# A change to a kernel

A Trainium2 kernel in raw Bass. Each change is traced through the code before it is run; then its result is given, and at the end why.

## The inputs

From the reference program:

~~~python
kernel_name = 'mk_conv_preact_d4_conv_nchw256_r4_035449'
~~~

The reference program's inputs, by name, type and shape:

~~~text
x: float32 [16, 64, 16, 16]
L0_conv_conv_w: float32 [68, 64]
L0_conv_conv_b: float32 [68]
L0_conv_fw3: float32 [64, 1, 3, 3]
L0_conv_fw5: float32 [64, 1, 5, 5]
L0_conv_fw7: float32 [64, 1, 7, 7]
L0_conv_key_w: float32 [1, 64]
L0_conv_key_b: float32 [1]
L0_conv_v1_w: float32 [4, 64]
L0_conv_v1_b: float32 [4]
L0_conv_ln_w: float32 [4]
L0_conv_ln_b: float32 [4]
L0_conv_v2_w: float32 [64, 4]
L0_conv_v2_b: float32 [64]
L1_conv_dw_w: float32 [64, 1, 3, 3]
L1_conv_dw_b: float32 [64]
L1_conv_om_w: float32 [216, 64]
L1_conv_om_b: float32 [216]
L1_conv_vp_w: float32 [64, 64]
L1_conv_vp_b: float32 [64]
L1_conv_op_w: float32 [64, 64]
L3_conv_alpha: float32 [64, 1, 1]
L3_conv_weight: float32 [64, 64, 3, 3]
~~~

## The kernel

This version passes the check below. Parts that the changes do not touch are left out, as marked.

~~~python
from contextlib import ExitStack
import concourse.bass as bass
from concourse import mybir
F32 = mybir.dt.float32
F16 = mybir.dt.float16
BF16 = mybir.dt.bfloat16
I32 = mybir.dt.int32
ALU = mybir.AluOpType
ACT = mybir.ActivationFunctionType
AX = mybir.AxisListType
B, C, HW, PX = 16, 64, 16, 256
P = 128
FULL = B * C * PX // P
# ... lines 14 to 18 left out
REACH = 16
# ... lines 20 to 22 left out
SX_V1, SX_V2B, SX_DWB, SX_KEY, SX_N = 0, 32, 40, 48, 56
def bass_preact_convs(nc, x, toep3, toep5, toep7, toepd, pw0, pw1, pw2, bias_n, small_x, key_b,
                      row_n, v2_w, alpha, sign_w, out):
    scratch_x2 = nc.dram_tensor("scratch_x2", (B * C * PX,), F32, kind="Internal").ap()
    ctx = ExitStack()
    with ctx:
        def sb(name, cols, dt=F32):
            return ctx.enter_context(nc.sbuf_tensor(name, [P, cols], dt))[:, :]
        def view(t, col, dims, p0=0, n=P):
            row = t.ap[0][0]
            return bass.AP(t.tensor, t.offset + p0 * row + col, [[row, n]] + [list(d) for d in dims])
        def dram(t, off, dims):
            return bass.AP(t.tensor, t.offset + off, [list(d) for d in dims])
        sems = {}
        def sem(name):
            if name not in sems:
                sems[name] = ctx.enter_context(nc.semaphore(name))
            return sems[name]
        xs = sb("xs", FULL)
        ident = sb("ident", P)
# ... lines 43 to 57 left out
        raw0, raw1, raw2 = sb("raw0", 192), sb("raw1", 640), sb("raw2", 128)
        k1 = sb("k1", 2560)
        k2 = sb("k2", 512)
        sN = sb("sN", 13)
        sX = sb("sX", SX_N)
        keyb = sb("keyb", 1)
        rowN = sb("rowN", 12)
        v2raw = sb("v2raw", 8)
# ... lines 66 to 71 left out
        mv = sb("mv", 16)
        rstd = sb("rstd", 8)
        arena = sb("arena", ARENA)
        def cut(lo, n):
# ... lines 76 to 85 stand in the diff
        gN, gX = cut(21504, 1024), cut(28928, FULL)
        v2k, kvk = cut(22400, P), cut(15360, G * P)
        ctxs = [cut(22528, FULL), cut(24576, FULL), cut(26624, FULL)]
        SLOT = PX + HW
        ctx_all = cut(17408, G * SLOT)
        tmp = cut(19584, FULL)
        tmpg = cut(11776, 2 * PX)
# ... lines 93 to 104 left out
        omX = cut(0, 32 * PX)
        vpad = cut(8192, 2560)
        hx = cut(20992, 3 * TAPS * PX)
        hy = cut(27904, 3 * TAPS * PX)
        xh1, xX, dwX = cut(20992, FULL), cut(23040, FULL), cut(25088, FULL)
# ... lines 110 to 112 left out
        ring = [turns[:, 2304 + c * 1024:3328 + c * 1024] for c in range(3)] + [cut(19968, 1024), cut(6912, 1024)]
        RING, SLOTS, ROW, LEAD = len(ring), 25, 5, 2
        A = sb("A", 3 * PX)
        ROWS = (0, 4, 1, 3, 2)
        FOLDS = [(by, dy) for by in ROWS for dy in range(3) if 0 <= by - dy < 3]
        folds = [cut(10752 + c * 2304, 2304) for c in range(4)] + [turns[:, 0:2304]]
        def folded_of(row, dx):
# ... lines 120 to 134 left out
        def maps_of(kind, dy, n=3):
# ... lines 136 to 147 left out
        def slot(s, p0=0, n=P):
# ... lines 149 to 157 left out
        wraw, wsgn = cut(32896, TAPS * 64), sb("wsgn", TAPS * P, BF16)
        HM = cut(14336, 3072).bitcast(F16)
        MH = cut(17408, 3072).bitcast(F16)
        colacc = cut(22528, NODE_BLOCKS * P)
        E = [cut(28672, 2048), cut(30720, 2048), cut(32768, 2048), cut(6144, 2048)]
# ... lines 163 to 169 left out
        o2, far_out = cut(0, 2048), cut(2048, 2048)
        x3S = cut(16384, 2048)
        apad = omN[1][:, 0:1296].bitcast(BF16)
        yout = cut(10240, 2048)
# ... lines 174 to 176 left out
        ps = ctx.enter_context(nc.psum_tensor("ps", [P, 4096], F32))[:, :]
        def bank(b, n=512):
            return ps[:, b * 512:b * 512 + n]
# ... lines 180 to 187 left out
        COL_PIECES = (16, 20, 24, 28, 0, 4, 8, 12)
        CONV_PAIRS, QUADS = 3, 4
        pw_order = [(0, 0), (0, 1), (1, 0), (1, 1), (0, 2), (1, 2)]
# ... lines 191 to 200 stand in the diff
            return view(t, base + nq, [(HW, HW), (slot, 8), (NQ, N4)])
        W = TAPS * PX
        Vd = cut(10752, 4096)
        acc, term = cut(14848, FULL), cut(16896, FULL)
        hxS, hyS, prS = hx[:, 0:W], hy[:, 0:W], hy[:, W:2 * W]
        xprime, wrapped = sb("xprime", 1), sb("wrapped", 1)
        def slow_vector(dve):
# ... lines 208 to 218 left out
            def row_of(t, dy):
                return t[:, 3 * dy * PX:3 * (dy + 1) * PX]
# ... lines 221 to 226 left out
            with dve.Fori(0, HW) as r:
                for dy in range(3):
                    dve.tensor_scalar(row_of(hxS, dy), maps_of(X, dy), xprime[:, 0:1], None, ALU.subtract)
# ... lines 230 to 236 left out
                with dve.Fori(0, HW) as s:
# ... lines 238 to 259 left out
                    for ch in range(8):
                        dve.tensor_tensor(out=term[:, ch * PX:(ch + 1) * PX], in0=Vd[:, bass.ds(s * HW + ch * 2 * PX, PX)],
# ... lines 262 to 267 left out
                for rows in range(2):
                    dve.tensor_copy(view(Vd, rows * PX, [(2 * PX, 8), (1, PX)]), view(ps, 0, [(PX, 8), (1, PX)]))
# ... lines 270 to 272 left out
            for half in (0, 64):
                dve.tensor_scalar(ps[half:half + 64, half * 16:half * 16 + 1024], acc[half:half + 64, 0:1024], 1.0, None,
                                  ALU.mult)
                ins = dve.tensor_scalar(ps[half:half + 64, 1024 - half * 16:2048 - half * 16],
# ... lines 277 to 286 left out
        block = ctx.enter_context(nc.Block())
        def nat(t, c4):
            return dram(t, c4 * 512, [(2048, 8), (65536, 4), (16384, 4), (1, 512)])
        def quad(t, c4):
            return view(t, 0, [(512, 4), (1, 512)], 32 * c4, 32)
        def load_images(eng, c4s, nq):
# ... lines 293 to 338 stand in the diff
                for c4 in range(C4):
                    sp.dma_start(t[32 * c4:32 * c4 + 32, :], dram(bias_n, (c4 ^ (2 * swap)) * 104, [(0, 32), (1, 104)])
                                 ).then_inc(sem("map_bias_in"), 16)
            for half in range(2):
                for c4 in range(2):
                    for sh in range(2):
                        row = (c4 + 2 * sh) * 8 + 4 * (sh ^ half)
                        sp.dma_start(raw2[64 * half + 32 * c4 + 16 * sh:64 * half + 32 * c4 + 16 * sh + 16, :],
                                     dram(pw2, row * 128, [(128, 4), (0, 4), (1, 128)])).then_inc(sem("raw2_in"), 16)
            sp.wait_ge(sem("x2_ready"), 2)
            sp.wait_ge(sem("x2_kept"), 2)
            for c4 in range(C4):
                sp.dma_start(nat(scratch_x2, c4), quad(xs, c4)).then_inc(sem("x2_out"), 16)
            sp.wait_ge(sem("x2_out"), 64)
            sp.dma_start(x2R, dram(scratch_x2, 0, [(64, P), (8192, 32), (1, 64)])).then_inc(sem("x2R_in"), 16)
            sp.wait_ge(sem("HM"), 4)
            sp.wait_ge(sem("MH"), 4)
            for t in (HM, MH):
                sp.dma_start(t[:, 4096:6144], t[:, 0:2048]).then_inc(sem("wrap_in"), 16)
            for i, q in enumerate((2, 3, 0, 1)):
                sp.wait_ge(sem("y_ready"), i + 1)
                sp.dma_start(dram(out, q * 65536, [(PX, P), (32768, 2), (1, PX)]),
                             view(yout, q * 512, [(PX, 2), (1, PX)])).then_inc(sem("y_out"), 16)
            sp.wait_ge(sem("y_out"), 64)
        @block.gpsimd
        def _(pool):
            done = [0]
            def link(ins):
                ins.then_inc(sem("pool_step"), 1)
                done[0] += 1
                pool.wait_ge(sem("pool_step"), done[0])
# ... lines 370 to 373 left out
            link(pool.memset(ident, 0.0))
            v = ident
# ... lines 376 to 379 left out
            for t, w, value in ((mean256, 16, 1.0 / 256), (pair_mean, 2, 0.5)):
                link(pool.memset(t, value))
                v = view(t, 0, [(w, P // w), (1, w)])
                link(pool.affine_select(out=v, in_=v, compare_op=ALU.is_ge, fill=0.0, base=0,
                                        pattern=[[-w, P // w], [0, w]], channel_multiplier=1))
                last = pool.affine_select(out=v, in_=v, compare_op=ALU.is_ge, fill=0.0, base=w - 1,
# ... lines 386 to 405 stand in the diff
                             view(v2raw, 0, [(1, 8), (0, 16)], 0, 32)).then_inc(sem("v2k_ready"), 1)
            for c in range(2):
                for j, o, n in map_runs:
                    last = pool.tensor_tensor(
                        out=view(k1, c * 1280 + 2 * (j // 8) * P + 4 * (j % 8), [(32, 8), (4, n), (1, 4)]),
                        in0=view(raw1, c * 320 + 64 * (o // 8) + o % 8, [(8, 8), (1, n), (0, 4)]),
                        in1=view(fold4, 0, [(0, 8), (0, n), (1, 4)]), op=ALU.mult)
            link(last)
            for kind in (Y, MASK, X):
                for tap in SWAPPED:
                    j, o = place(kind, tap), given(kind, tap)
                    for c in range(2):
                        for half in range(2):
                            last = pool.tensor_tensor(
                                out=view(k1, c * 1280 + 2 * (j // 8) * P + half * 64 + 4 * (j % 8), [(P, 2), (32, 2), (1, 4)]),
                                in0=view(raw1, c * 320 + 64 * (o // 8) + (1 - half) * 16 + o % 8, [(32, 2), (8, 2), (0, 4)]),
# ... lines 422 to 449 left out
            pool.tensor_copy(ident16, ident).then_inc(sem("graph_ready"), 1)
# ... lines 451 to 461 left out
            def mask_hats(hat, dy):
                v = hy[:, hat * W + dy * 3 * PX:hat * W + (dy + 1) * 3 * PX]
                pool.tensor_tensor(out=v, in0=v, in1=maps_of(MASK, dy), op=ALU.mult).then_inc(sem("masked"), 1)
            def fold_rows(*mine):
# ... lines 466 to 468 left out
                for dx in range(3):
                    for i in mine:
                        by, dy = FOLDS[i]
# ... lines 472 to 508 left out
        def _(act):
            def load_table(func):
                act.activation(table_out, eps[:, :], func).then_inc(sem("table"), 1)
            act.dma_start(raw0, dram(pw0, 0, [(192, 32), (0, 4), (1, 192)])).then_inc(sem("raw0_in"), 16)
            load_images(act, (2, 3), 0)
            load_images(act, (2, 3), 1)
            act.wait_ge(sem("ones_ready"), 4)
# ... lines 516 to 563 stand in the diff
            act.activation(kE[64:P, :], kC[0:64, :], ACT.Exp).then_inc(sem("key_exp"), 1)
            act.wait_ge(sem("table"), 2)
            load_table(ACT.Sqrt)
            root(vrs[0:16, :], vmv[0:16, 1:2])
            def add_context(nq):
                act.wait_ge(sem("x1_summed"), nq + 1)
                for c2 in range(C2):
                    act.activation(xs[:, nq * 512 + c2 * PX:nq * 512 + (c2 + 1) * PX], bank(4 + nq)[:, c2 * PX:(c2 + 1) * PX],
                                   ACT.Identity, bias=vaddN[:, (2 * nq + c2) * HW:(2 * nq + c2) * HW + 1]
                                   ).then_inc(sem("x1_ready"), 1)
            act.wait_ge(sem("vadd_turned"), 1)
            for nq in range(3):
                add_context(nq)
# ... lines 577 to 579 left out
            def values(h):
                for s in range(2):
                    act.wait_ge(sem("value_done"), 2 * h + s + 1)
                    act.activation(view(omN[1], h * 1024 + s * PX, [(512, 2), (1, PX)]),
                                   view(bank(s if h else 4 + 2 * s), 0, [(PX, 2), (1, PX)]),
                                   ACT.Identity, bias=sN[:, 11 + s:12 + s]).then_inc(sem("value_bias"), 1)
            values(0)
            act.wait_ge(sem("biasd_ready"), 2)
            for t in range(QUADS):
                act.wait_ge(sem("dw_done"), t + 1)
                for c4hi in range(2):
                    v = c4hi * QUADS + t
                    act.activation(dwX[:, v * PX:(v + 1) * PX], bank(2 * t + c4hi, PX),
                                   ACT.Identity, bias=biasd[:, v:v + 1]).then_inc(sem("dw_bias"), 1)
# ... lines 594 to 598 left out
            def below(t, kind, taps):
                for tap in taps:
                    ins = act.activation(tap_map(t, tap), one_map(kind, tap), ACT.Relu, scale=-1.0,
                                         bias=bias_col(minus_bias, kind, tap))
                return ins
            def above(t, kind, taps):
                for tap in taps:
                    ins = act.activation(tap_map(t[:, 2 * W:3 * W], tap), one_map(kind, tap), ACT.Relu,
                                         bias=bias_col(map_bias, kind, tap))
                return ins
            def size_of(t, kind, taps):
                for tap in taps:
                    act.activation(tap_map(t, tap), one_map(kind, tap), ACT.Abs,
                                   bias=bias_col(map_bias, kind, tap)).then_inc(sem("sizes"), 1)
# ... lines 613 to 622 left out
            def row_y(dy, first, second):
                taps = range(3 * dy, 3 * dy + 3)
                first(hy, Y, taps).then_inc(sem("hats_y"), 1)
# ... lines 626 to 628 left out
                rest_of_one(hy1, sizes_y, dy).then_inc(sem("hats_y"), 1)
# ... lines 630 to 633 left out
            def rest_of_x(dy):
                rest_of_one(hx1, hx1, dy).then_inc(sem("hats_x"), 1)
# ... lines 636 to 656 left out
            act.activation(beyond[:, 0:W], hx1, ACT.Relu, scale=-1.0, accum_out=over[:, 1:2]).then_inc(sem("over"), 1)
            def keep_nodes(q):
                if q >= 2:
                    act.wait_ge(sem("xx"), q + 1)
                act.activation(view(XT, q * 512, [(256, 2), (64, C4), (1, 64)]), nodes(ps, q), ACT.Relu).then_inc(sem("xt"), 1)
            def keep_sum(s):
                act.wait_ge(sem("sum_moments"), 2 * s + 2)
                act.activation(view(xs, s * PX, [(512, 2), (1, PX)]), view(bank(4 + s), 0, [(PX, 2), (1, PX)]),
                               ACT.Copy).then_inc(sem("x2_kept"), 1)
# ... lines 666 to 672 left out
            for j in range(2):
                act.activation(view(xh2, j * 512, [(PX, 2), (1, PX)]), view(bank(4), j * PX, [(512, 2), (1, PX)]), ACT.Identity,
                               bias=shift2[:, j:j + 1], scale=rstd[:, j:j + 1]).then_inc(sem("xhat2"), 1)
# ... lines 676 to 686 left out
            for q in range(4):
                act.wait_ge(sem("xx"), q + 1)
                act.activation(view(hm, q * 1536, [(192, 8), (128, 2), (1, 64)]), view(xx, q * 512, [(64, 8), (0, 2), (1, 64)]),
                               ACT.Copy).then_inc(sem("h_half"), 1)
                if q in (1, 2):
                    keep_nodes(q + 1)
            for q in range(3):
                act.wait_ge(sem("turn_done"), 2 * q + 1)
                act.activation(view(HM, q * P, [(4 * P, 8), (1, P)]), view(turned(q, 0), 0, [(P, 8), (1, P)]),
                               ACT.Copy).then_inc(sem("HM"), 1)
# ... lines 697 to 706 left out
            for t in range(2):
                for i in range(REACH):
# ... lines 709 to 712 left out
                    c, row = i * P, REACH * (1 - t) + i
                    act.activation(far_out[:, c:c + P], ps[:, c:c + P], ACT.Exp, scale=0.5 / SPLIT ** 2,
                                   accum_out=row16[:, row:row + 1]).then_inc(sem("far_exp"), 1)
                if t == 0:
                    act.wait_ge(sem("simii"), 1)
                    act.activation(dexp, simii, ACT.Exp, scale=0.5 / SPLIT ** 2, bias=half[:, :]).then_inc(sem("dexp"), 1)
            act.wait_ge(sem("table"), 3)
            load_table(ACT.Sqrt)
            for h in (1, 0):
                root(rstd[:, 4 * h:4 * h + 4], pvar[:, 4 * h:4 * h + 4])
                act.wait_ge(sem("apad"), 8 - 4 * h)
                act.activation(x3S[:, 1024 * h:1024 * h + 1024], x3_bank(h, 1024), ACT.Copy).then_inc(sem("x3_kept"), 1)
        @block.vector
        def _(dve):
            done = [0]
            def link(ins):
                ins.then_inc(sem("dve_step"), 1)
                done[0] += 1
                dve.wait_ge(sem("dve_step"), done[0])
# ... lines 732 to 741 left out
            def group_norm(dst, ready, before, first=0, n=NQ, meanwhile=None):
                images = range(first, first + n)
# ... lines 744 to 750 left out
                inverse_root(rstd[:, first:first + n], meanwhile=meanwhile)
                for q in images:
                    dve.tensor_scalar(dst[:, q * 512:(q + 1) * 512], xs[:, q * 512:(q + 1) * 512], mv[:, 2 * q:2 * q + 1],
                                      rstd[:, q:q + 1], ALU.subtract, ALU.mult).then_inc(sem(ready), 1)
# ... lines 755 to 758 left out
            dve.memset(keyb, 0.0).then_inc(sem("keyb_zero"), 1)
            dve.wait_ge(sem("ident_ready"), 1)
            dve.tensor_reduce(fold4, view(ident, 0, [(1, 4), (4, 32)]), AX.X, ALU.add).then_inc(sem("fold_ready"), 1)
            dve.tensor_reduce(fold16, view(ident, 0, [(1, 16), (16, 8)]), AX.X, ALU.add).then_inc(sem("fold_ready"), 1)
            dve.tensor_reduce(group_of[0:32, :], view(ident, 0, [(4, 8), (1, 4)], 0, 32), AX.X, ALU.add).then_inc(sem("fold_ready"), 1)
# ... lines 764 to 777 stand in the diff
            dve.tensor_scalar(mask4, mask4, 256.0, None, ALU.mult).then_inc(sem("mask_ready"), 1)
# ... lines 779 to 817 stand in the diff
                dve.wait_ge(sem("ctx_summed"), max(1, ctx_sums(m)))
            def global_gated(h):
                dve.wait_ge(sem("glob_done"), 1)
                link(dve.tensor_tensor(out=view(tmp, h * 1024, [(PX, 4), (HW, HW), (1, HW)]),
                                       in0=view(bank(0), h * 64, [(HW, 4), (0, HW), (1, HW)]),
                                       in1=view(gX, 3 * PX, [(0, 4), (HW, HW), (1, HW)]), op=ALU.mult))
            def global_added(h):
                link(dve.tensor_tensor(out=view(tmp, h * 1024, [(PX, 4), (1, PX)]),
                                       in0=view(ctx_all, 4 * h * SLOT, [(SLOT, 4), (1, PX)]),
                                       in1=view(tmp, h * 1024, [(PX, 4), (1, PX)]), op=ALU.add))
            def turned_back(nq):
                dve.transpose(to_rows_in(ctxs[0], nq), cols(tmp, 0, PX, nq)).then_inc(sem("ctx_turned"), 1)
# ... lines 830 to 833 left out
            dve.wait_ge(sem("small_in"), 48)
            link(dve.tensor_tensor(out=view(kC, 0, [(HW, HW), (1, HW)]), in0=view(gX, 3 * PX, [(HW, HW), (1, HW)]),
                                   in1=view(bank(1), 0, [(0, HW), (1, HW)]), op=ALU.mult))
            link(dve.scalar_tensor_tensor(out=kS, in0=bank(7, PX), scalar=keyb[:, 0:1], in1=kC, op0=ALU.add, op1=ALU.add))
# ... lines 838 to 841 left out
            dve.tensor_scalar(diag[0:16, :], ident[0:16, 0:16], gmax[0:16, 0:1], None, ALU.mult).then_inc(sem("max_diag"), 1)
# ... lines 843 to 854 left out
            link(dve.scalar_tensor_tensor(out=vrow[0:16, :], in0=view(bank(2), 128, [(1, 4)], 0, 16),
                                          scalar=rden[0:16, 0:1], in1=rowN[0:16, 0:4], op0=ALU.mult, op1=ALU.add))
# ... lines 857 to 860 left out
            link(dve.tensor_tensor(out=vrow[0:16, :], in0=vrow[0:16, :], in1=rowN[0:16, 4:8], op=ALU.mult))
            link(dve.tensor_tensor(out=vrow[0:16, :], in0=vrow[0:16, :], in1=rowN[0:16, 8:12], op=ALU.add))
            dve.tensor_scalar(view(vwide, 0, [(4, 8), (1, 4)], 0, 16), view(vrow, 0, [(0, 8), (1, 4)], 0, 16), 0.0, None,
                              ALU.max).then_inc(sem("v1_relu"), 1)
            turned_back(2)
            dve.wait_ge(sem("v1_turned"), 1)
            dve.tensor_tensor(out=view(vdiag, 0, [(HW, 8), (1, HW)], 0, 32), in0=view(group_of, 0, [(1, 8), (0, HW)], 0, 32),
                              in1=view(bank(2), 320, [(0, 8), (1, HW)], 0, 32), op=ALU.mult).then_inc(sem("vdiag"), 1)
            turned_back(3)
            dve.wait_ge(sem("v2_done"), 1)
            link(dve.tensor_tensor(out=view(vadd, 0, [(HW, 8), (1, HW)]), in0=view(bank(3), 128, [(HW, 8), (1, HW)]),
                                   in1=view(sX, SX_V2B, [(1, 8), (0, HW)]), op=ALU.add))
            dve.transpose(view(vaddN, 0, [(2 * HW, NQ), (HW, C2), (1, HW)]),
                          view(vadd, 0, [(1, NQ), (HW, 8), (NQ, N4)])).then_inc(sem("vadd_turned"), 1)
            for h in range(2):
                group_norm(xh1, "xhat1", lambda q: dve.wait_ge(sem("x1_ready"), 2 * q + 2), 2 * h, 2)
            dve.wait_ge(sem("xhat1"), 4)
            for nq in range(NQ):
                dve.transpose(cols(xX, 0, PX, nq), to_rows_in(xh1, nq)).then_inc(sem("xX_turned"), 1)
# ... lines 880 to 890 left out
            for swap, t in enumerate(bias_rows):
                ins = dve.scalar_tensor_tensor(out=view(map_bias, 32 * swap, [(8, 4), (1, 8)]),
                                               in0=view(minus_bias, 32 * swap, [(8, 4), (1, 8)]), scalar=second[:, 0:1],
# ... lines 894 to 903 stand in the diff
            dve.wait_ge(sem("vpad_zero"), 1)
            turn_values(0)
            turn_values(1)
            dve.wait_ge(sem("dw_bias"), G)
            for nq in range(NQ):
                dve.transpose(to_rows_in(dN, nq), cols(dwX, 0, PX, nq)).then_inc(sem("dN_ready"), 1)
            turn_values(2)
            turn_values(3)
            def turn_maps(js, h):
                for nq in (2 * h, 2 * h + 1):
                    dve.wait_ge(sem("maps_done"), 4 * js + 2 * h + 2)
                    b = maps_bank(js, h, 0)
                    dve.transpose(cols(omX, 8 * js * PX, PX, nq), view(bank(b), (nq % 2) * PX, [(HW, HW), (512, C2), (1, HW)])
# ... lines 917 to 930 left out
            for p in range(SLOTS):
# ... lines 932 to 939 left out
                for hh in range(2):
# ... lines 941 to 943 left out
                    dve.tensor_tensor(out=view(ring[m % RING], 0, [(512, 2), (PX, 2), (1, PX)]),
                                      in0=view(vpad, 2 * hh * 320 + by * HW, [(4 * 320, 2), (320, 2), (1, PX)]),
                                      in1=view(slot(p), 0, [(0, 2), (0, 2), (1, PX)]), op=ALU.mult).then_inc(sem("window_prod"), 1)
# ... lines 947 to 952 left out
            for nq in range(NQ):
                dve.transpose(to_rows_in(oN, nq), cols(ps, 0, PX, nq)).then_inc(sem("window_turned"), 1)
# ... lines 955 to 1006 left out
            def keep_turned(dst, q, which, done):
                dve.wait_ge(sem("turn_done"), 2 * q + which + 1)
                dve.tensor_copy(view(dst, q * P, [(4 * P, 8), (1, P)]),
                                view(turned(q, which), 0, [(P, 8), (1, P)])).then_inc(sem(done), 1)
# ... lines 1011 to 1034 left out
            def add_wrapped(i):
                k, high = i % 4, NODE_BLOCKS - 1 - i
                parts = ((i + 1, 1, high), (0, high + 1, REACH - 1 - high)) if high else ((8, 9, 7), (0, 1, 8))
# ... lines 1038 to 1110 left out
        def _(pe):
            def pointwise(dst, w, nset, s, src, h, ready, begun=False):
                for c2 in range(C2):
                    ins = pe.matmul(dst, w[:, (c2 * nset + s) * P:(c2 * nset + s + 1) * P],
# ... lines 1115 to 1130 stand in the diff
            def key_values(t):
# ... lines 1132 to 1138 stand in the diff
            warmed = [0]
            def warm_up(n, b=7):
                for _ in range(n):
                    ins = pe.matmul(bank(b, P), ident, ident, start=True, stop=True)
# ... lines 1143 to 1146 left out
            pe.wait_ge(sem("k0_ready"), 1)
            for h, s in pw_order:
                pe.wait_ge(sem("xhat0"), 2 * h + 2)
                pointwise(bank(3 * h + s), k0, 3, s, xh, h, "l0_pw")
# ... lines 1151 to 1159 stand in the diff
                    pe.wait_ge(sem("l0_pw_bias"), 6)
                need = max(0, m - CONV_PAIRS + 1)
                if l:
# ... lines 1163 to 1170 stand in the diff
            key_values(QUADS - 2)
            pe.wait_ge(sem("gelu"), 12)
            pe.wait_ge(sem("means_ready"), 2)
            pe.wait_ge(sem("rows3"), QUADS)
            pe.matmul(bank(0, P), mean256, view(ctx_all, PX, [(SLOT, G), (1, HW)]), start=True, stop=True).then_inc(sem("glob_done"), 1)
            key_values(QUADS - 1).then_inc(sem("kv_done"), 1)
            pe.wait_ge(sem("rowsums"), 1)
            pe.matmul(bank(1, HW), mean256, rowsums, start=True, stop=True).then_inc(sem("kvg_done"), 1)
            pe.wait_ge(sem("kmax"), 1)
            pe.transpose(view(bank(2), 0, [(1, 64)], 0, 16), kmax[0:64, :], ident[0:64, 0:64]).then_inc(sem("kmax_turned"), 1)
            pe.wait_ge(sem("max_diag"), 1)
            pe.wait_ge(sem("ones_ready"), 4)
# ... lines 1183 to 1189 stand in the diff
            residual(1, xs, True)
            pe.wait_ge(sem("v1_rows"), 2)
            pe.matmul(view(bank(2), 128, [(1, 4)], 0, 16), Fy[64:P, :], view(mean256, 64, [(HW, 4)], 64, 64), start=True, stop=True)
            pe.matmul(view(bank(2), 256, [(1, 1)], 0, 16), Ey[64:P, :], view(mean256, 64, [(1, 1)], 64, 64), start=True,
# ... lines 1194 to 1199 stand in the diff
            pe.transpose(view(bank(2), 320, [(1, HW)], 0, 32), vwide[0:16, :], ident[0:16, 0:16]).then_inc(sem("v1_turned"), 1)
            pe.wait_ge(sem("ctx_turned"), 2)
            residual(1, ctxs[0], False)
# ... lines 1203 to 1205 left out
            for nq in range(2, NQ):
                pe.wait_ge(sem("ctx_turned"), nq + 1)
                residual(nq, ctxs[0], False)
# ... lines 1209 to 1212 left out
            pe.wait_ge(sem("k1_ready"), 2)
            pe.wait_ge(sem("xhat1"), 2)
            pe.wait_ge(sem("x1_ready"), 6)
# ... lines 1216 to 1226 stand in the diff
            def accumulate(p, hh):
                bx = p % ROW
                pe.wait_ge(sem("window_prod"), 2 * p + hh + 1)
                w = ident if bx == 2 else shift[bx]
# ... lines 1231 to 1237 left out
            def add_term(s, i, swapped, n):
                lists = terms(s, False), terms(s, True)
                j = 1 - i if swapped else i
                f, col = lists[swapped][n]
                mine, other = len(lists[swapped]), len(lists[not swapped])
                bx = s % ROW
                w = ident if bx == 2 else shift[4 - bx]
                return pe.matmul(slot(s, 64 * j, 64), view(w, 64 * i, [(1, 64)], 64 * i, 64),
# ... lines 1246 to 1248 left out
            def build_slots(t):
                if t + 1 == 0:
                    pe.wait_ge(sem("fold_first"), 1)
                elif t + 1 < SLOTS and t + 1 >= ROW and (t + 1) % ROW < 3:
                    row, dx = divmod(t + 1, ROW)
                    pe.wait_ge(sem("folded"), folded_of(row, dx))
# ... lines 1255 to 1304 left out
            for nq in range(NQ):
                pe.wait_ge(sem("xhat2"), nq + 1)
# ... lines 1307 to 1332 left out
            def span(i, k, edges):
                if not isinstance(i, int) or i >= 2:
                    pe.wait_ge(sem("exp_done"), i - 1)
                b0 = (k % 2) * 4
# ... lines 1337 to 1430 left out
def lay_out(np, a):
# ... lines 1432 to 1460 left out
    w0, b0 = rows(a["L0_conv_conv_w"]), a["L0_conv_conv_b"]
    pw0 = np.concatenate([outs(w0[..., :64]), gates(w0[..., 64:])], axis=2)
    om, vp = rows(a["L1_conv_om_w"]), rows(a["L1_conv_vp_w"])
    pw1 = np.concatenate([groups(maps(om), 27), groups(vp.reshape(32, 2, 8, 8), 8)], axis=2)
    op = a["L1_conv_op_w"].reshape(64, 4, 2, 8).transpose(1, 3, 2, 0).reshape(32, 2, 64)
    bias = np.concatenate([outs(b0[:64]), gates(b0[64:]), groups(maps(a["L1_conv_om_b"]), 27),
# ... lines 1467 to 1479 left out
~~~

## The check

Each version is built for the chip and then run in the instruction-level simulator with its race detector on. The run must end, and the outputs must be finite and agree with the reference within bounds. A version can fail by a data race, a semaphore race, a deadlock, NaN or inf, wrong values, a read of memory that it has not written, or a refusal by the build. The simulator fills memory that was never written with NaN and refuses most reads of bytes that still belong to an earlier tile.

## Change 1, to the kernel above

~~~diff
--- before.py
+++ after.py
@@ -76,10 +76,11 @@
             assert lo + n <= ARENA
             return arena[:, lo:lo + n]
         wt3, wt5, wt7, wtd = cut(0, 1536), cut(3072, 2560), cut(8192, 3584), cut(30976, 1536)
-        band3, band5, band7, bandd = cut(1536, 384), cut(1920, 640), cut(5632, 896), cut(32512, 384)
+        band5 = cut(1920, 640)
         mask4 = sb("mask4", 4)
-        turn0, bias0 = sb("turn0", 192), sb("bias0", 2)
-        rawv, biasd_in, biasd = sb("rawv", 128), sb("biasd_in", 16), sb("biasd", 8)
+        turned_x, key_v1 = sb("turned_x", 2 * SX_N), sb("key_v1", 40)
+        rows_back = sb("rows_back", P)
+        rawv, biasd = sb("rawv", 128), sb("biasd", 8)
         k0 = cut(34048, 768)
         xh = cut(15360, FULL)
         tN, tX = cut(17408, FULL), cut(19456, FULL)
@@ -191,10 +192,14 @@
         conv_order = [(l, i - l) for i in range(QUADS + 2) for l in range(3) if 0 <= i - l < QUADS]
         def ctx_sums(m):
             return sum(l > 0 for l, g in conv_order[:m + 1])
-        swapped_rows = [(64 * gp + 32 * c4lo + 16 * c4hi, 16 * c4hi + 8 * c4lo + gp)
+        turned_rows = [(64 * gp + 32 * c4lo + 16 * c4hi, 16 * c4hi + 8 * c4lo + 4 * gp)
                         for gp in range(2) for c4lo in range(2) for c4hi in range(2)]
-        def pair_of(ctx, l, t):
-            return view(ctx, 2 * t * PX, [(PX, 2), (1, PX)]) if l != 1 else view(ctx, t * PX, [(QUADS * PX, 2), (1, PX)])
+        def pair_of(ctx, t):
+            return view(ctx, t * PX, [(QUADS * PX, 2), (1, PX)])
+        def weights_in_place(wt, k):
+            return lambda slot, row, i: view(wt, slot * k + row, [(8 * k, 64)], 64 * i, 64)
+        def weights_spread(wt, k):
+            return lambda slot, row, i: view(wt, (slot * k + row) * 64, [(1, 64)], 64 * i, 64)
         def to_rows_in(t, nq):
             return view(t, nq * 512, [(HW, HW), (PX, C2), (1, HW)])
         def cols(t, base, slot, nq):
@@ -293,46 +298,46 @@
             for c4 in c4s:
                 eng.dma_start(view(xs, nq * 512, [(1, 512)], 32 * c4, 32),
                               dram(x, c4 * 512 + nq * 16384, [(2048, 8), (65536, 4), (1, 512)])).then_inc(sem(f"x_in{nq}"), 16)
-        def bands(eng, dst, src, k, done):
+        def bands(eng, wt, src, k, done):
             w = 128 * k
-            eng.dma_start(dst, dram(src, 0, [(w, P), (1, w)])).then_inc(sem(done), 16)
-        def spread(eng, wt, band, k, ready):
-            for b in range(4):
-                ins = eng.tensor_scalar(view(wt, 16 * b, [(1, HW), (64, 8 * k)]), view(band, 0, [(8 * k, HW), (1, 8 * k)]),
-                                        mask4[:, b:b + 1], None, ALU.mult)
-            ins.then_inc(sem(ready), 1)
-        swapped_parts = [(gp, c4hi, b) for gp in range(2) for c4hi in range(2) for b in range(4)]
-        WT7_ACT = 12
-        def spread_swapped(eng, wt, band, k, ready, parts):
-            for gp, c4hi, b in parts:
-                eng.tensor_scalar(view(wt, c4hi * 4 * k * 64 + 16 * b, [(1, HW), (64 * k, 4), (64, k)], 64 * gp, 64),
-                                  view(band, gp * k, [(8 * k, HW), (2 * k, 4), (1, k)], 64 * c4hi, 64),
-                                  mask4[64 * c4hi:64 * c4hi + 64, b:b + 1], None, ALU.mult).then_inc(sem(ready), 1)
+            for ch in range(8):
+                eng.dma_start(view(wt, (ch % 4) * w, [(1, w)], 16 * ch, 16), dram(src, ch * HW * w, [(w, HW), (1, w)])
+                              ).then_inc(sem(done), 16)
+        turned_parts = [(gp, c4hi, b) for gp in range(2) for c4hi in range(2) for b in range(4)]
+        WT5_ACT = 8
+        def band5_part(gp, c4hi, b):
+            return (view(wt5, c4hi * 20 * 64 + 16 * b, [(1, HW), (64, 20)], 64 * gp, 64),
+                    view(band5, gp * 20, [(40, HW), (1, 20)], 64 * c4hi, 64), mask4[64 * c4hi:64 * c4hi + 64, b:b + 1])
         @block.sync
         def _(sp):
             load_images(sp, (0, 1), 0)
             load_images(sp, (0, 1), 1)
-            bands(sp, band3, toep3, 3, "band3_in")
             load_images(sp, (0, 1), 2)
             load_images(sp, (0, 1), 3)
-            bands(sp, band7, toep7, 7, "band7_in")
+            sp.dma_start(band5, dram(toep5, 0, [(640, P), (1, 640)])).then_inc(sem("band5_in"), 16)
             sp.dma_start(sN, dram(bias_n, 0, [(13, 32), (0, 4), (1, 13)])).then_inc(sem("bias_in"), 16)
-            for p, row in swapped_rows:
-                sp.dma_start(view(bias0, 0, [(1, 2)], p, 16),
-                             dram(bias_n, row * 13, [(2 * 13, 4), (0, 4), (1, 2)])).then_inc(sem("bias0_in"), 16)
-            bands(sp, band5, toep5, 5, "band5_in")
-            bands(sp, bandd, toepd, 3, "bandd_in")
+            sp.wait_ge(sem("wt_zero"), 1)
+            bands(sp, wt3, toep3, 3, "wt3_in")
+            sp.wait_ge(sem("wt_zero"), 2)
+            bands(sp, wt7, toep7, 7, "wt7_in")
+            sp.dma_start(sX, dram(small_x, 0, [(SX_N, 8), (0, 16), (1, SX_N)])).then_inc(sem("smallx_in"), 16)
+            sp.wait_ge(sem("keyb_zero"), 1)
+            sp.dma_start(keyb[0:64, :], dram(key_b, 0, [(0, 64), (1, 1)])).then_inc(sem("small_in"), 16)
+            sp.dma_start(rowN[0:16, :], dram(row_n, 0, [(0, 16), (1, 12)])).then_inc(sem("small_in"), 16)
+            sp.dma_start(v2raw[0:32, :], dram(v2_w, 0, [(8, 8), (64, 4), (1, 8)])).then_inc(sem("small_in"), 16)
             for gp in range(2):
                 for c4hi in range(2):
-                    sp.dma_start(view(biasd_in, 8 * c4hi, [(1, 8)], 64 * gp, 64),
-                                 dram(small_x, SX_DWB + 4 * c4hi * SX_N, [(SX_N, 4), (0, 16), (1, 8)])
-                                 ).then_inc(sem("biasd_in"), 16)
-            for p, row in swapped_rows:
-                sp.dma_start(raw1[p:p + 16, :], dram(pw1, row * 640, [(2 * 640, 4), (0, 4), (1, 640)])
+                    sp.dma_start(view(turned_x, SX_N * c4hi, [(1, SX_N)], 64 * gp, 64),
+                                 dram(small_x, 4 * c4hi * SX_N, [(SX_N, 4), (0, 16), (1, SX_N)])
+                                 ).then_inc(sem("turned_in"), 16)
+            for p, row in turned_rows:
+                sp.dma_start(raw1[p:p + 16, :], dram(pw1, row * 640, [(640, 4), (0, 4), (1, 640)])
                              ).then_inc(sem("raw1_in"), 16)
             for c in range(2):
                 sp.dma_start(rawv[:, 64 * c:64 * c + 64],
                              dram(pw1, 256 + 320 * c, [(640, 32), (0, 4), (1, 64)])).then_inc(sem("rawv_in"), 16)
+            sp.wait_ge(sem("wt_zero"), 3)
+            bands(sp, wtd, toepd, 3, "wtd_in")
             sp.dma_start(alphaT[:, :], dram(alpha, 0, [(0, 2), (1, 64)])).then_inc(sem("l3_in"), 16)
             sp.dma_start(wraw, dram(sign_w, 0, [(0, 2), (576, 64), (1, 576)])).then_inc(sem("l3_in"), 16)
             for swap, t in enumerate(bias_rows):
@@ -386,20 +391,27 @@
                                           pattern=[[w, P // w], [0, w]], channel_multiplier=-1)
                 last.then_inc(sem("means_ready"), 1)
                 pool.wait_ge(sem("means_ready"), 1 if w == 16 else 2)
+                for wt in ((wt3, wt7) if w == 16 else (wtd,)):
+                    pool.memset(wt, 0.0).then_inc(sem("wt_zero"), 1)
             pool.wait_ge(sem("fold_ready"), 3)
-            pool.wait_ge(sem("wt7_late"), 16 - WT7_ACT)
             pool.wait_ge(sem("raw1_in"), 128)
             pool.wait_ge(sem("rawv_in"), 32)
             for c in range(2):
                 pool.tensor_tensor(out=view(k1, c * 1280 + 1024, [(4, 64), (1, 4)]), in0=view(rawv, c * 64, [(1, 64), (0, 4)]),
                                    in1=view(fold4, 0, [(0, 64), (1, 4)]), op=ALU.mult).then_inc(sem("k1_ready"), 1)
-            pool.wait_ge(sem("smallx_in"), 16)
+            pool.wait_ge(sem("turned_in"), 64)
+            pool.wait_ge(sem("k1_ready"), 2)
+            for gp in range(2):
+                link(pool.tensor_copy(view(key_v1, 0, [(4, 2), (1, 4)], 64 * gp, 64),
+                                      view(turned_x, SX_KEY + 4 * gp, [(SX_N, 2), (1, 4)], 64 * gp, 64)))
+                link(pool.tensor_copy(view(key_v1, 8, [(16, 2), (1, 16)], 64 * gp, 64),
+                                      view(turned_x, SX_V1 + 16 * gp, [(SX_N, 2), (1, 16)], 64 * gp, 64)))
             pool.wait_ge(sem("l0_pw"), 6)
             same_x = view(fold16, 0, [(0, 8), (0, 4), (1, HW)])
             pool.tensor_tensor(out=view(kvk, 0, [(P, 8), (HW, 4), (1, HW)]), in0=same_x,
-                               in1=view(sX, SX_KEY, [(1, 8), (0, 4), (0, HW)]), op=ALU.mult).then_inc(sem("kvk_ready"), 1)
+                               in1=view(key_v1, 0, [(1, 8), (0, 4), (0, HW)]), op=ALU.mult).then_inc(sem("kvk_ready"), 1)
             pool.tensor_tensor(out=view(kvk, 64, [(P, 8), (HW, 4), (1, HW)]), in0=same_x,
-                               in1=view(sX, SX_V1, [(4, 8), (1, 4), (0, HW)]), op=ALU.mult).then_inc(sem("kvk_ready"), 1)
+                               in1=view(key_v1, 8, [(4, 8), (1, 4), (0, HW)]), op=ALU.mult).then_inc(sem("kvk_ready"), 1)
             pool.wait_ge(sem("small_in"), 48)
             pool.wait_ge(sem("g_turned"), 4)
             pool.tensor_copy(view(v2k, 0, [(16, 8), (1, 16)], 0, 32),
@@ -516,48 +528,33 @@
             load_table(ACT.Sqrt)
             load_images(act, (2, 3), 2)
             load_images(act, (2, 3), 3)
-            act.dma_start(sX, dram(small_x, 0, [(SX_N, 8), (0, 16), (1, SX_N)])).then_inc(sem("smallx_in"), 16)
-            act.wait_ge(sem("keyb_zero"), 1)
-            act.dma_start(keyb[0:64, :], dram(key_b, 0, [(0, 64), (1, 1)])).then_inc(sem("small_in"), 16)
-            act.dma_start(rowN[0:16, :], dram(row_n, 0, [(0, 16), (1, 12)])).then_inc(sem("small_in"), 16)
-            act.dma_start(v2raw[0:32, :], dram(v2_w, 0, [(8, 8), (64, 4), (1, 8)])).then_inc(sem("small_in"), 16)
             roots = [0]
             def root(dst, src, add_eps=True):
                 roots[0] += 1
                 act.wait_ge(sem("root_asked"), roots[0])
                 act.activation(dst, src, ACT.Sqrt, bias=eps[0:dst.shape[0], :] if add_eps else 0.0).then_inc(sem("root_given"), 1)
             spreads = [0]
-            def spread_wt7(n):
-                for gp, c4hi, b in swapped_parts[spreads[0]:spreads[0] + n]:
-                    act.activation(view(wt7, c4hi * 28 * 64 + 16 * b, [(1, HW), (7 * 64, 4), (64, 7)], 64 * gp, 64),
-                                   view(band7, gp * 7, [(56, HW), (14, 4), (1, 7)], 64 * c4hi, 64), ACT.Copy,
-                                   scale=mask4[64 * c4hi:64 * c4hi + 64, b:b + 1]).then_inc(sem("wt7_ready"), 1)
+            def spread_wt5(n):
+                for part in turned_parts[spreads[0]:spreads[0] + n]:
+                    dst, src, mask = band5_part(*part)
+                    act.activation(dst, src, ACT.Copy, scale=mask).then_inc(sem("wt5_ready"), 1)
                 spreads[0] += n
             root(rstd[:, 0:2], view(mv, 1, [(2, 2)]))
-            act.wait_ge(sem("mask_ready"), 1)
-            act.wait_ge(sem("band7_in"), 16)
-            spread_wt7(3)
             root(rstd[:, 2:4], view(mv, 5, [(2, 2)]))
             act.wait_ge(sem("bias_in"), 16)
-            act.wait_ge(sem("bias0_in"), 128)
+            act.wait_ge(sem("mask_ready"), 1)
             for i, (h, s) in enumerate(pw_order):
                 act.wait_ge(sem("l0_pw"), i + 1)
                 o = view(tN, h * 1024 + s * PX, [(512, 2), (1, PX)]) if s < 2 else view(gN, h * 512, [(PX, 2), (1, PX)])
                 act.activation(o, view(bank(3 * h + s), 0, [(PX, 2), (1, PX)]), ACT.Identity,
-                               bias=bias0[:, s:s + 1] if s < 2 else sN[:, s:s + 1]).then_inc(sem("l0_pw_bias"), 1)
-                spread_wt7(1)
+                               bias=sN[:, s:s + 1]).then_inc(sem("l0_pw_bias"), 1)
+                if i == 0:
+                    act.wait_ge(sem("band5_in"), 16)
+                spread_wt5((1, 1, 1, 2, 2, 1)[i])
             for m, (l, t) in enumerate(conv_order):
                 act.wait_ge(sem("conv_done"), m + 1)
-                act.activation(pair_of(ctxs[l], l, t), view(ps, 1024 * (m % CONV_PAIRS), [(512, 2), (1, PX)]),
+                act.activation(pair_of(ctxs[l], t), view(ps, 1024 * (m % CONV_PAIRS), [(512, 2), (1, PX)]),
                                ACT.Gelu).then_inc(sem("gelu"), 1)
-                if 1 <= m < 3:
-                    spread_wt7((0, 2, 1)[m])
-                if m == 6:
-                    act.wait_ge(sem("bandd_in"), 16)
-                if 6 <= m < 10:
-                    b = m - 6
-                    act.activation(view(wtd, 16 * b, [(1, HW), (64, 24)]), view(bandd, 0, [(24, HW), (1, 24)]), ACT.Copy,
-                                   scale=mask4[:, b:b + 1]).then_inc(sem("wtd_ready"), 1)
             act.wait_ge(sem("table"), 1)
             load_table(ACT.Exp)
             act.wait_ge(sem("key_centred"), 1)
@@ -764,14 +761,12 @@
             dve.wait_ge(sem("fold_ready"), 3)
             link(dve.tensor_reduce(fourths, view(ident, HW, [(32, C4), (1, HW)]), AX.X, ALU.add))
             dve.tensor_reduce(second, fourths, AX.X, ALU.add).then_inc(sem("second_ready"), 1)
+            for c4hi in range(2):
+                for gp in range(2):
+                    dve.tensor_copy(view(rows_back, 64 * c4hi + 16 * gp, [(32, 2), (4, 4), (1, 4)]),
+                                    view(ident, 64 * gp + 16 * c4hi, [(32, 2), (4, 4), (1, 4)])).then_inc(sem("rows_back"), 1)
             dve.wait_ge(sem("raw0_in"), 16)
-            for c in range(2):
-                for s in range(2):
-                    for gp in range(2):
-                        dve.tensor_copy(view(turn0, c * 96 + s * 32 + gp * 16, [(8, 2), (4, 2), (1, 4)]),
-                                        view(raw0, c * 96 + s * 32 + gp, [(8, 2), (16, 2), (2, 4)]))
-            link(dve.tensor_copy(view(turn0, 64, [(96, 2), (1, 32)]), view(raw0, 64, [(96, 2), (1, 32)])))
-            dve.tensor_tensor(out=view(k0, 0, [(4, 192), (1, 4)]), in0=view(turn0, 0, [(1, 192), (0, 4)]),
+            dve.tensor_tensor(out=view(k0, 0, [(4, 192), (1, 4)]), in0=view(raw0, 0, [(1, 192), (0, 4)]),
                               in1=view(fold4, 0, [(0, 192), (1, 4)]), op=ALU.mult).then_inc(sem("k0_ready"), 1)
             dve.wait_ge(sem("means_ready"), 1)
             link(dve.tensor_tensor(out=mask4, in0=view(mean256, 0, [(HW, 4)]), in1=view(mean256, 64, [(HW, 4)]), op=ALU.add))
@@ -779,39 +774,37 @@
             dve.wait_ge(sem("mask_ready"), 1)
             for h in range(2):
                 group_norm(xh, "xhat0", lambda q: dve.wait_ge(sem(f"x_in{q}"), 64), 2 * h, 2)
-                dve.wait_ge(sem("band3_in"), 16)
-                spread_swapped(dve, wt3, band3, 3, "wt3_ready", swapped_parts[8 * h:8 * h + 8])
+            dve.wait_ge(sem("band5_in"), 16)
             for h in range(2):
+                for part in turned_parts[WT5_ACT + 4 * h:WT5_ACT + 4 * h + 4]:
+                    to, src, mask = band5_part(*part)
+                    dve.tensor_scalar(to, src, mask, None, ALU.mult).then_inc(sem("wt5_ready"), 1)
                 dve.wait_ge(sem("l0_pw_bias"), 2 * h + 2)
                 for nq in (2 * h, 2 * h + 1):
                     dve.transpose(cols(tX, 0, PX, nq), to_rows_in(tN, nq)).then_inc(sem("t_turned"), 1)
-            dve.wait_ge(sem("band5_in"), 16)
-            spread(dve, wt5, band5, 5, "wt5_ready")
-            dve.wait_ge(sem("band7_in"), 16)
-            spread_swapped(dve, wt7, band7, 7, "wt7_late", swapped_parts[WT7_ACT:])
             dve.wait_ge(sem("l0_pw_bias"), 6)
             for nq in range(NQ):
                 dve.transpose(cols(gX, 0, PX, nq), view(gN, nq * PX, [(HW, HW), (0, C2), (1, HW)])).then_inc(sem("g_turned"), 1)
             dve.wait_ge(sem("g_turned"), 4)
             dve.wait_ge(sem("t_turned"), 4)
             for m, (l, t) in enumerate(conv_order):
-                dst = view(ctx_all, 2 * t * SLOT, [(SLOT, 2), (1, PX)])
-                pair, gated = pair_of(ctxs[l], l, t), view(tmpg, 0, [(PX, 2), (1, PX)])
+                dst = view(ctx_all, t * SLOT, [(QUADS * SLOT, 2), (1, PX)])
+                pair, gated = pair_of(ctxs[l], t), view(tmpg, 0, [(PX, 2), (1, PX)])
                 gate = view(gX, l * PX, [(0, 2), (1, PX)])
                 dve.wait_ge(sem("gelu"), m + 1)
                 if l == 0:
                     link(dve.tensor_tensor(out=dst, in0=pair, in1=gate, op=ALU.mult))
                     continue
                 if l == 1:
-                    for gp, c4hi in ((0, 0), (0, 1), (1, 0), (1, 1)):
-                        v = c4hi * QUADS + t
-                        ins = dve.tensor_tensor(out=tmpg[64 * c4hi:64 * c4hi + 64, gp * PX:(gp + 1) * PX],
-                                                in0=ctxs[1][64 * gp:64 * gp + 64, v * PX:(v + 1) * PX],
-                                                in1=gX[64 * gp:64 * gp + 64, PX:2 * PX], op=ALU.mult)
+                    for c4hi, gp in ((0, 0), (0, 1), (1, 0), (1, 1)):
+                        v = gp * QUADS + t
+                        ins = dve.tensor_tensor(out=tmpg[64 * gp:64 * gp + 64, c4hi * PX:(c4hi + 1) * PX],
+                                                in0=ctxs[1][64 * c4hi:64 * c4hi + 64, v * PX:(v + 1) * PX],
+                                                in1=gX[64 * c4hi:64 * c4hi + 64, PX:2 * PX], op=ALU.mult)
                     link(ins)
                 else:
-                    dve.tensor_reduce(view(ctx_all, 2 * t * SLOT + PX, [(SLOT, 2), (1, HW)]),
-                                      view(ctxs[2], 2 * t * PX, [(PX, 2), (1, HW), (HW, HW)]),
+                    dve.tensor_reduce(view(ctx_all, t * SLOT + PX, [(QUADS * SLOT, 2), (1, HW)]),
+                                      view(ctxs[2], t * PX, [(QUADS * PX, 2), (1, HW), (HW, HW)]),
                                       AX.X, ALU.add).then_inc(sem("rows3"), 1)
                     link(dve.tensor_tensor(out=gated, in0=pair, in1=gate, op=ALU.mult))
                 dve.tensor_tensor(out=dst, in0=dst, in1=gated, op=ALU.add).then_inc(sem("ctx_summed"), 1)
@@ -894,10 +887,10 @@
                                                in1=view(t, 3, [(2, 4), (13, 8)]), op0=ALU.mult, op1=ALU.add)
             link(ins)
             dve.tensor_scalar(minus_bias, map_bias, -1.0, None, ALU.mult).then_inc(sem("map_bias"), 1)
-            dve.wait_ge(sem("biasd_in"), 64)
+            dve.wait_ge(sem("turned_in"), 64)
             for gp in range(2):
                 dve.tensor_copy(view(biasd, 0, [(4, 2), (1, 4)], 64 * gp, 64),
-                                view(biasd_in, gp, [(8, 2), (2, 4)], 64 * gp, 64)).then_inc(sem("biasd_ready"), 1)
+                                view(turned_x, SX_DWB + 4 * gp, [(SX_N, 2), (1, 4)], 64 * gp, 64)).then_inc(sem("biasd_ready"), 1)
             def turn_values(nq):
                 dve.wait_ge(sem("value_bias"), 2 + 2 * (nq // 2))
                 dve.transpose(cols(vpad, 2 * HW, 20 * HW, nq), to_rows_in(omN[1], nq)).then_inc(sem("v0_ready"), 1)
@@ -1115,16 +1108,16 @@
                                     view(src, h * 1024 + c2 * PX, [(512, 2), (1, PX)]), start=(c2 == 0 and not begun),
                                     stop=(c2 == 1))
                 ins.then_inc(sem(ready), 1)
-            def depthwise(b0, wt, k, src, t, swapped, ready):
+            def depthwise(b0, weights, k, src, t, ready):
                 r = k // 2
                 rows = [0] + [d for d in range(-r, r + 1) if d]
                 for n, dy in enumerate(rows):
                     y0, y1 = max(0, -dy), HW - max(0, dy)
                     for i in range(2):
                         for j in range(2):
-                            slot = j * QUADS + t if swapped else 2 * t + j
+                            slot = j * QUADS + t
                             ins = pe.matmul(view(bank(b0 + i), y0 * HW, [(1, (y1 - y0) * HW)], 64 * j, 64),
-                                            view(wt, (slot * k + dy + r) * 64, [(1, 64)], 64 * i, 64),
+                                            weights(slot, dy + r, i),
                                             view(src, slot * PX + (y0 + dy) * HW, [(1, (y1 - y0) * HW)], 64 * i, 64),
                                             start=(n == 0), stop=(n == k - 1))
                 ins.then_inc(sem(ready), 1)
@@ -1132,7 +1125,7 @@
                 pe.wait_ge(sem("rows3"), t + 1)
                 pe.wait_ge(sem("ctx_summed"), ctx_sums(conv_order.index((2, t))))
                 pe.wait_ge(sem("kvk_ready"), 2)
-                for g in (2 * t, 2 * t + 1):
+                for g in (t, QUADS + t):
                     ins = pe.matmul(bank(7, SLOT), kvk[:, g * P:(g + 1) * P], ctx_all[:, g * SLOT:(g + 1) * SLOT],
                                     start=(g == 0), stop=(g == G - 1))
                 return ins
@@ -1151,9 +1144,7 @@
             pe.wait_ge(sem("t_turned"), 4)
             for m, (l, t) in enumerate(conv_order):
                 if t == 0:
-                    pe.wait_ge(sem(("wt3_ready", "wt5_ready", "wt7_ready")[l]), (16, 1, WT7_ACT)[l])
-                    if l == 2:
-                        pe.wait_ge(sem("wt7_late"), 16 - WT7_ACT)
+                    pe.wait_ge(sem(("wt3_in", "wt5_ready", "wt7_in")[l]), (128, 16, 128)[l])
                 if m == 0:
                     pe.wait_ge(sem("l0_pw_bias"), 4)
                 elif m == 1:
@@ -1163,8 +1154,8 @@
                     need = max(need, conv_order.index((l - 1, t)) + 1)
                 if need:
                     pe.wait_ge(sem("gelu"), need)
-                depthwise(2 * (m % CONV_PAIRS), (wt3, wt5, wt7)[l], (3, 5, 7)[l], (tX, ctxs[0], ctxs[1])[l], t, l != 1,
-                          "conv_done")
+                weights = (weights_in_place(wt3, 3), weights_spread(wt5, 5), weights_in_place(wt7, 7))[l]
+                depthwise(2 * (m % CONV_PAIRS), weights, (3, 5, 7)[l], (tX, ctxs[0], ctxs[1])[l], t, "conv_done")
                 if l == 2 and t > 1:
                     key_values(t - 2)
             warm_up(14, 6)
@@ -1183,7 +1174,8 @@
             pe.matmul(view(bank(3), 0, [(1, 16)], 0, 64), ones[0:16, 0:64], diag[0:16, :], start=True,
                       stop=True).then_inc(sem("max_spread"), 1)
             def residual(nq, src, first):
-                ins = pe.matmul(bank(4 + nq), ident, src[:, nq * 512:(nq + 1) * 512], start=first, stop=not first)
+                ins = pe.matmul(bank(4 + nq), ident if first else rows_back, src[:, nq * 512:(nq + 1) * 512],
+                                start=first, stop=not first)
                 if not first:
                     ins.then_inc(sem("x1_summed"), 1)
             residual(0, xs, True)
@@ -1194,6 +1186,7 @@
                       stop=True).then_inc(sem("v1_done"), 1)
             residual(2, xs, True)
             residual(3, xs, True)
+            pe.wait_ge(sem("rows_back"), 4)
             pe.wait_ge(sem("ctx_turned"), 1)
             residual(0, ctxs[0], False)
             pe.wait_ge(sem("v1_relu"), 1)
@@ -1216,11 +1209,11 @@
             values(0)
             pe.wait_ge(sem("x1_ready"), 8)
             pe.wait_ge(sem("xX_turned"), 4)
-            pe.wait_ge(sem("wtd_ready"), 4)
+            pe.wait_ge(sem("wtd_in"), 128)
             for t in range(QUADS):
                 if t == 2:
                     pe.wait_ge(sem("value_bias"), 2)
-                depthwise(2 * t, wtd, 3, xX, t, False, "dw_done")
+                depthwise(2 * t, weights_in_place(wtd, 3), 3, xX, t, "dw_done")
             pe.wait_ge(sem("dw_bias"), 2)
             values(1)
             pe.wait_ge(sem("dw_bias"), G)
~~~

### Trace

1. Hunks in order.
   - Arena cuts: `band3`, `band7`, `bandd`, `turn0`, `bias0` and `biasd_in` go. `turned_x` (112 columns), `key_v1` (40) and `rows_back` (128) come in. Net growth is 70 floats a partition, 280 bytes.
   - Helpers: `turned_rows`, `pair_of`, and two weight-view builders.
   - `bands` writes straight into `wt3`, `wt7` and `wtd`. `band5` is still spread.
   - Sync queue: takes over the loads of `sX`, `keyb`, `rowN` and `v2raw`, with new waits on `wt_zero` and `keyb_zero`.
   - Pool: zeroes the three weight tiles, builds `key_v1`, and drops its waits on `wt7_late` and `smallx_in`.
   - Scalar: spreads 8 parts of `wt5`, and uses `sN` for all L0 biases.
   - Vector: builds `rows_back`, spreads 8 parts of `wt5`, and uses new slot orders.
   - Tensor: new slot and weight addressing, `rows_back` in `residual`, new weight waits.

2. In-place weights. `view(wt, (ch % 4) * w, [(1, w)], 16 * ch, 16)` with k=3 has w=384. ch=0 fills partitions 0-15, columns 0-383. ch=5 fills 80-95, columns 384-767. ch=7 fills 112-127, columns 1152-1535. `wt3` has 1536 columns, so it fits, and k=7 ends at 3584. The read `slot * k + row, [(8 * k, 64)]` ends at 7*3+2+24*63=1535. Output column 16*b+xo reads the old band's column xo*8k+slot*k+row. The rest of each half is zero from the memset, so the block diagonal is intact.

3. Zero, load, read. Pool increments `wt_zero` for `wt3`, `wt7`, `wtd` in that order, and sync waits for 1, 2, 3. Each tile gets 8 DMAs x 16 = 128, and the tensor queue waits for `wt3_in` 128, `wt7_in` 128 and `wtd_in` 128. `gX` ends at 28928+2048=30976, where `wtd` begins, so the early memset does not touch it. Cuts on left-out lines cannot be checked.

4. Can the new sync waits deadlock? All images on that queue precede them. `wt_zero` needs pool constants only, and `keyb_zero` is an early vector memset. Neither waits on a later sync load in printed lines.

5. `wt5`. Scalar issues 1+1+1+2+2+1=8 parts, vector issues `turned_parts[8:12]` and `[12:16]`, total 16, equal to the tensor wait. Every part follows `band5_in` on its engine except scalar's first: `if i == 0: act.wait_ge(...)` stands before `spread_wt5`, so that one is covered too. Each (gp, c4hi) has 4 b x 16 x 20 = 1280 columns, all of its quarter.

6. Do the channel orders compose? `tX` is natural: partition 16*ch+x, slot c8. `slot = j * QUADS + t` reads half i and writes bank b0+i at partition 64*j. `pair_of` stores it at slot 4*i+t, so conv3 output has halves exchanged. Conv5 reads slot 4j+t in half i, which needs band half j, slots 4i+t. `band5_part(i, j, b)` takes partitions 64*j and columns i*20. Match. Its output is natural again, so in-place `wt7` is right, and conv7 output is turned.

7. Conv dependencies. Conv (1,0) reads slots 0 and 4, written by gelu (0,0), index 0, need 1. A middle trip (2,1) reads slots 1 and 5 of `ctxs[1]`, written by (1,1). The last, (2,3), reads 3 and 7 from (1,3). The waits cover these.

8. Gated sums. For l=1, `tmpg[64*gp, c4hi]` takes `ctxs[1][64*c4hi, gp*4+t]`, which turns natural into the order of `dst`. Both SBUF inputs start at 64*c4hi, one quadrant. For l=0 and 2 the source is already turned.

9. Key values. `(t, QUADS + t)` runs 0,4,1,5,2,6,3,7: start at g=0, stop at g=7. `key_v1[64*gp, 4*c4hi+t]` comes from row 4*c4hi+chlo, key column 4*gp+t, the channel `ctx_all` holds there. V1 columns 8+16*c4hi take `SX_V1+16*gp`, ending at 39. The copies are linked and `turned_in` reaches 4*16=64.

10. Residual. After the back transpose the partition is 64gp+32c4lo+16c4hi+4t+n4. `rows_back` column 64c4hi+32c4lo+16gp+4t+n4 copies the identity column of that partition, which restores natural order. Four increments, wait 4. L0 input now stays natural, so dropping `turn0` and `bias0` agrees. `dN` is turned with c8=4gp+t, matching `raw1` rows and `biasd` from `SX_DWB + 4 * gp`.

11. Removed wait on `smallx_in`. Old chain: the `sX` load, `pool.wait_ge(sem("smallx_in"), 16)`, later the pool copy with `v2k_ready`, the v2 matmul, `v2_done`, and the vector instruction. Does a reader of `sX` remain? Yes: `in1=view(sX, SX_V2B, [(1, 8), (0, HW)])` in the `vadd` instruction. Directly before it stands only `dve.wait_ge(sem("v2_done"), 1)`.

12. Is the load ordered some other way? Sync issues `sX` with `smallx_in`, then three `small_in` loads and four `turned_in` loads. Vector waits `small_in` 48 and pool waits `turned_in` 64, both other DMAs' counts. The Trainium skill's page "DMA: Bandwidth & Descriptors" says completion is not FIFO per issuing engine, and that only the full count shows a transfer's data landed. The later waits therefore do not order the `sX` write before the `vadd` read. No printed line of the new version waits for `smallx_in`. Left-out vector lines (830-833, 838-841, 843-854, 857-860) could hold such a wait. The printed style places a wait beside its first use, and none is there.

13. Other removed waits. `bias0_in`, `biasd_in`, `band3_in`, `band7_in` and `bandd_in` lost their readers too. `wt7_late` guarded weights now covered by `wt7_in`. `keyb`, `rowN` and `v2raw` keep `small_in` 48, and the `keyb` load still follows `keyb_zero` on sync.

14. Weighing. Layout, counts and space hold up, and values would come out right since the `sX` load is issued long before its use. The one open place is the `sX` load against the `vadd` read, whose only visible ordering was the deleted pool wait. A data race is the forecast, with doubt left by the hidden vector lines.

Verdict before the run: it fails with a data race (chance of passing: 42 in 100).

### Result

The version failed with a semaphore race.

~~~text
SemaphoreRace: The program ends on core 0 but no engine of the core is ordered after these semaphore increments. Wait for each on core 0 before the program ends (a plain Pool drain also waits for Pool's own DMAs):
  semaphore $109 smallx_in: SP (I-80) (incremented it to 16)
~~~

## Trying a fix

Steps 11 and 12 found it: `smallx_in`, the message's $109, raised to 16 by SP at I-80, has no waiter since the pool's wait went. The repair supplies one before the `vadd` read of `sX`; on vector it orders that reader directly.

~~~diff
--- before.py
+++ after.py
@@ -862,4 +862,5 @@
             turned_back(3)
             dve.wait_ge(sem("v2_done"), 1)
+            dve.wait_ge(sem("smallx_in"), 16)
             link(dve.tensor_tensor(out=view(vadd, 0, [(HW, 8), (1, HW)]), in0=view(bank(3), 128, [(HW, 8), (1, HW)]),
                                    in1=view(sX, SX_V2B, [(1, 8), (0, HW)]), op=ALU.add))
~~~

One load raises `smallx_in` by 16, so the wait for 16 covers that whole load, orders the `vadd` read after it and gives the increment an engine ordered behind it. The load waits only for `wt_zero` and earlier sync work, so no cycle is visible and no space is added. The remaining risk is a wrong value that the first message hid; the traced layouts make that the smaller chance. Chance of passing: 87 in 100.

The patched version passed the check.

The pass confirms that a wait for 16 on vector, before the `vadd` read, is enough: it puts vector after the increment, which cures the reported fault, and it orders the read after the load by the load's own semaphore. The run shows neither values nor order on a chip, where the patched version was not run. No part of the change is given up; vector waits for one more load. No run tested the other hunks alone.

## Why change 1 failed

By the message's own rule, each increment that it lists must have some engine ordered after it by the program's end. Before the change the pool's wait, needed for its own reads of `sX`, met that rule and also protected the `vadd` reader. Moving pool to `key_v1` removed its need, not the reader's.

Harm on a chip is unclear, and no run shows it. The Trainium skill's page "DMA: Bandwidth & Descriptors" says a semaphore increment lands only after every earlier write from the same SDMA engine. The later `keyb` load has 64 as slowest dimension on both sides, so by that page's formula it likely runs on all 16 engines. Vector's earlier `small_in` wait for 48 may therefore already cover the `sX` data. The same page still names the DMA's own completion semaphore as the ordering an author has.

The trace in hindsight. Steps 11 and 12 reached the place: "No printed line of the new version waits for `smallx_in`". Steps 12 and 14 went wrong in turning this only into a data race on `sX`. The increment itself was not followed to the end of the program. A list of each `then_inc` against its waits would have shown an orphan on every schedule.

Step 12 also overstated the DMA page with "The later waits therefore do not order the `sX` write". The page's example denies order where the later DMA uses fewer engines. Step 12 did not work out the engine count of `keyb[0:64, :]`, and it passed over the strongly ordered increment. Step 14's "whose only visible ordering was the deleted pool wait" leaves out the same `small_in` wait.

Step 1 has a small slip without effect on the verdict: it lists `turn0`, `bias0` and `biasd_in` as arena cuts, but they were separate `sb` tensors, as are `turned_x`, `key_v1` and `rows_back`.

The message names no data race. Why the checker reported none is not shown. The patched version's pass agrees with the layout and count checks of steps 2, 5, 6 and 9.

To carry over. When a change removes a wait because its engine no longer reads the buffer, search for every other wait on that semaphore and every other reader. A remaining DMA increment that no engine is ordered after by the program's end fails this check, even where the DMA's data may have landed in time.
